# A change to a kernel

A Trainium2 kernel in raw Bass. Each change is traced through the code before it is run; then its result is given, and at the end why.

## The inputs

From the reference program:

~~~python
kernel_name = 'mk_conv_attn_hybrid_d2_conv_nchw512_r2_d289b2'
~~~

The reference program's inputs, by name, type and shape:

~~~text
x: float32 [8, 256, 32, 32]
L0_conv_norm_w: float32 [256]
L0_conv_norm_b: float32 [256]
L0_conv_qkv_w: float32 [768, 256]
L0_conv_qkv_b: float32 [768]
L0_conv_proj_w: float32 [256, 256]
L0_conv_proj_b: float32 [256]
L1_attn_W_K: float32 [256, 256]
L1_attn_b_K: float32 [256]
L1_attn_W_Q: float32 [256, 256]
L1_attn_b_Q: float32 [256]
L1_attn_W_V: float32 [256, 256]
L1_attn_b_V: float32 [256]
L1_attn_W_O: float32 [256, 256]
L1_attn_b_O: float32 [256]
L1_ffn_expert_sel: float32 [32, 256]
L1_ffn_keys: float32 [32, 256, 64]
L1_ffn_values: float32 [32, 64, 256]
~~~

## The kernel

This version passes the check below. Parts that the changes do not touch are left out, as marked.

~~~python
from contextlib import ExitStack
import numpy as np
import concourse.bass as bass
from concourse import mybir
ACT = mybir.ActivationFunctionType
ALU = mybir.AluOpType
AX_X = mybir.AxisListType.X
F32 = mybir.dt.float32
F32R = mybir.dt.float32r
BF16 = mybir.dt.bfloat16
P = 128
HALF = 512
HEADS_PER_GROUP = 4
MASKED = -1.0e30
def spread(main, side):
    out, done = [], 0
    for n, step in enumerate(main):
        out.append(step)
        upto = len(side) * (n + 1) // len(main)
        out += side[done:upto]
        done = upto
    return out
class Steps:
    def __init__(self, tiles, halves, channel_tiles, expert_tiles):
        self.tiles, self.halves, self.groups, self.experts = tiles, halves, channel_tiles, expert_tiles
    def qk(self, st, g, halves=None):
        out = []
        for hf in range(self.halves) if halves is None else halves:
            out += [("qk", st, g, "q", hf), ("qk", st, g, "k", hf), ("stack", st, g, hf)]
# ... lines 30 to 70 stand in the diff
LINKS = {"gn": 11, "norm": 1, "lna": 1, "lnb": 5, "logits": 5}
N_CONSTS = 15
def events(steps):
    kinds = {}
    def add(kind, key):
        kinds.setdefault(kind, {})[key] = len(kinds.get(kind, {})) + 1
    turn = {"one": 0, "two": 0}
# ... lines 78 to 80 left out
    for s in steps:
        kind = s[0]
        add(kind, s)
        if kind in ("gn", "qk", "v", "out", "lna", "lnb", "logits", "turn", "up"):
# ... lines 85 to 88 left out
        if kind in ("top", "row"):
            use("two", s)
        if kind in ("norm", "down"):
# ... lines 92 to 107 stand in the diff
    PH = HALF // P
    G = HEADS_PER_GROUP
    HD = P // G
    MID = 3 * HD
    ET = E * H // P
    EPT = P // H
# ... lines 114 to 120 stand in the diff
    EVENTS = {name: events(steps) for name, steps in SECTIONS.items()}
    class Section:
        def __init__(self, name, it=None):
# ... lines 124 to 127 left out
        def value(self, kind, n):
            before = {"first": [], "head": ["first"], "body": ["first", "head"], "last": ["first", "head"]}
            n += sum(self.total(b, kind) for b in before[self.name])
            if self.name == "body":
                return (self.it - 1) * self.total("body", kind) + n
            if self.name == "last":
                return (B - 1) * self.total("body", kind) + n
            return n
        def wait(self, eng, semaphore, kind, n, each=1):
            value = self.value(kind, n)
            if isinstance(value, int) and value <= 0:
                return
            if self.name == "body" and n + self.total("first", kind) + self.total("head", kind) <= 0:
                assert kind == "up"
                return
            eng.wait_ge(semaphore, value * each)
        def bank(self, u):
            return next((b, self.no[b][u]) for b in ("one0", "one1", "two0", "two1") if u in self.no.get(b, {}))
    def cols(st, i):
        return P * (i + 1) if st else T
    def first(st, hf, k):
# ... lines 149 to 154 stand in the diff
        def sb(name, shape, dt=F32):
            return ctx.enter_context(nc.sbuf_tensor(name, shape, dt))
        def sem(name):
            return ctx.enter_context(nc.semaphore(name))
        w_hi = sb("w_hi", [P, 8, CT, C], F32R)
        w_lo = sb("w_lo", [P, 8, CT, C], F32R)
        bias = sb("bias", [P, 8, CT])
# ... lines 162 to 167 left out
        mask_kq = sb("mask_kq", [P, P], BF16)
        mean_w = sb("mean_w", [P, P])
        block_w = sb("block_w", [P, P])
# ... lines 171 to 196 stand in the diff
        rtmp = squares[:, 0, :]
        w_tok = squares[:, 0, 0:TT * E].rearrange("p (i e) -> p i e", e=E)
        rest = squares[:, 1, 0:TT * (E + 8)].rearrange("p (i e) -> p i e", e=E + 8)
        gated = probs[:, 0, :, :]
        gate_bc = probs[:, 1, :, :]
        ps_two = ctx.enter_context(nc.psum_tensor("ps_two", [P, 2, T], F32))
# ... lines 203 to 208 stand in the diff
        weights_hi = sem("weights_hi")
        weights_lo = sem("weights_lo")
        x_loaded = sem("x_loaded")
        bank_full = {b: sem(f"{b}_full") for b in ("one0", "one1", "two0", "two1")}
        bank_read = {b: sem(f"{b}_read") for b in ("one0", "one1", "two0", "two1")}
        squared_read = sem("squared_read")
        offsets = sem("offsets")
        linked = sem("linked")
# ... lines 217 to 233 stand in the diff
        sel_exp = sem("sel_exp")
        gates = sem("gates")
        gates_out = sem("gates_out")
        gate_in = [sem(f"gate_in{n}") for n in range(RING)]
        expert_in = [sem(f"expert_in{n}") for n in range(RING)]
        downed = sem("downed")
        stored = sem("stored")
        def f(ap):
            return ap.bitcast(F32)
        def run(eng, emit):
            emit(Section("first"), None)
            emit(Section("head"), 0)
            with eng.Fori(1, B) as it:
                emit(Section("body", it), it)
            emit(Section("last"), B)
        block = ctx.enter_context(nc.Block())
        @block.sync
        def _(sp):
            sp.dma_start(x_in[:, :, :], x[0].rearrange("(k p) t -> p k t", p=P)).then_inc(x_loaded, 16)
            sp.dma_start(probs[:, :, :, :].rearrange("p a g t -> p (a g t)"),
                         mats.rearrange("p m k c -> p (m k c)")).then_inc(weights_in, 16)
            sp.dma_start(bias[:, :, :], vecs).then_inc(weights_in, 16)
            sp.dma_start(gnw[:, :, :], norm_wb).then_inc(weights_in, 16)
            sp.dma_start(sel_w[:, :, :], sel_t).then_inc(weights_in, 16)
            def emit(sec, it):
                def hold(semaphore, kind, n, each=1):
                    sec.wait(sp, semaphore, kind, n, each)
                    sp.sem_inc(passed, 1)
# ... lines 262 to 322 stand in the diff
                        where = out[B - 1:B] if sec.name == "last" else out[bass.ds(it - 1, 1)]
                        sp.dma_start(where.rearrange("a (k p) t -> p (a k) t", p=P)[:, :, half(hf)],
                                     x_res[:, :, half(hf)]).then_inc(stored, 16)
            run(sp, emit)
            last = Section("last")
            last.wait(sp, gates_out, "turn", 1, 16 * TT)
            last.wait(sp, stored, "down", NH, 16)
        @block.gpsimd
        def _(pool):
            pool.memset(ident[:], 0.0).then_inc(consts, 1)
            pool.memset(ident_bf[:], 0.0).then_inc(consts, 1)
            pool.memset(minus_bf[:], 0.0).then_inc(consts, 1)
# ... lines 335 to 337 left out
            pool.memset(mean_w[:], 1.0 / C).then_inc(consts, 1)
# ... lines 339 to 350 left out
                               channel_multiplier=1).then_inc(consts, 1)
            pool.wait_ge(consts, 14)
# ... lines 353 to 358 stand in the diff
                (lh, ll), (rh, rl) = lhs, rhs
                pe.matmul(acc, lh, rh, start=start, stop=False)
                pe.matmul(acc, lh, rl, start=False, stop=False)
                return pe.matmul(acc, ll, rh, start=False, stop=stop)
            def parts(m, k, lo, hi):
                return w_hi[:, m, k, lo:hi], w_lo[:, m, k, lo:hi]
            def acts(k, lo, hi):
                return act_hi[:, k, lo:hi], act_lo[:, k, lo:hi]
            def emit(sec, it):
                def bank(u):
                    b, n = sec.bank(u)
                    sec.wait(pe, bank_read[b], b, n - 1)
                    return (ps_one if b[:3] == "one" else ps_two)[:, int(b[3]), :]
                def filled(mm, u):
                    mm.then_inc(bank_full[sec.bank(u)[0]], 1)
# ... lines 374 to 379 stand in the diff
                    n = 2 if wide else G
# ... lines 381 to 390 stand in the diff
                                  probs[:, sec.no["mix"][s] % 2, j, a:HALF],
                                  start=(k == 0), stop=(k == last_tile(st, hf)))
                def sums(s):
                    _, st, g, hf, k, _ = s
                    a = first(st, hf, k)
                    for j in range(G):
                        mm = pe.matmul(ps_acc[HD * j:HD * j + HD, 1, a:HALF], ones32[:],
                                       probs[:, sec.no["mix"][s] % 2, j, a:HALF],
                                       start=(k == 0), stop=(k == last_tile(st, hf)))
                    mm.then_inc(mixed, 1)
                def times_down(hf, j):
                    m = hf * ET + j
                    read(("up", hf, j))
                    if j == 0:
                        sec.wait(pe, acc_read, "acc", sec.no["acc"][("down", hf)] - 1)
# ... lines 406 to 408 left out
                    mm.then_inc(downed, 1)
                for s in sec.steps:
                    kind = s[0]
                    if kind == "gn":
                        sec.wait(pe, gn_stats, "gn", sec.no["gn"][s])
                        filled(pe.matmul(bank(s)[:, 0:2 * CT], block_w[:],
                                         small[:, 0, :, :].rearrange("p k s -> p (k s)"),
# ... lines 416 to 423 stand in the diff
                        for k in range(CT):
                            mm = split(acc, parts(m, k, P * g, P * g + P),
                                       acts(k, HALF * hf, HALF * hf + HALF), k == 0, k == CT - 1)
                        filled(mm, s)
                    elif kind == "v":
                        _, st, n = s
                        acc = bank(s)
                        for i in range(2):
                            at = (2 * n + i) * P
                            for k in range(CT):
                                mm = split(acc[:, C * i:C * i + C], acts(k, at, at + P),
                                           parts(4 * st + 2, k, 0, C), k == 0, k == CT - 1)
# ... lines 436 to 444 stand in the diff
                            c1 = min(c0 + HALF, n_keys)
                            diag = st == 1 and c1 == n_keys
                            mm = pe.matmul(acc[:, c0:c1], q_st[0:MID, g, j, P * i:P * i + P],
                                           k_st[0:MID, g, j, c0:c1], start=True, stop=not diag)
                            if diag:
# ... lines 450 to 467 stand in the diff
                        for n in range(G // per):
                            if n == G // per // 2 and k > 0:
# ... lines 470 to 472 left out
                            for j in range(per * n, per * n + per):
                                at = acc[:, HALF * (j % per):HALF * (j % per) + HALF]
# ... lines 475 to 479 left out
                            filled(mm, u)
                        if k > 0:
# ... lines 482 to 493 stand in the diff
                                       acts(k, HALF * hf, HALF * hf + HALF), k == 0, k == CT - 1)
                        filled(mm, s)
                    elif kind == "lna":
                        _, ln, hf = s
# ... lines 498 to 503 left out
                    elif kind == "lnb":
                        sec.wait(pe, squared, "lnb", sec.no["lnb"][s])
# ... lines 506 to 517 left out
                    elif kind == "turn":
                        sec.wait(pe, gates, "logits", 0)
# ... lines 520 to 524 left out
                        filled(mm, s)
                    elif kind == "up":
# ... lines 527 to 533 stand in the diff
                                           start=(k == 0), stop=(k == CT - 1))
                        filled(mm, s)
# ... lines 536 to 545 left out
        def _(act):
# ... lines 547 to 551 left out
            def emit(sec, it):
# ... lines 553 to 556 left out
                def read(u):
                    b, n = sec.bank(u)
                    sec.wait(act, bank_read[b], b, n)
                def done(ins, u):
                    ins.then_inc(bank_read[sec.bank(u)[0]], 1)
# ... lines 562 to 566 left out
                for s in sec.steps:
                    kind = s[0]
                    if kind == "gn":
                        gn_seen += 1
                        sec.wait(act, gn_var, "gn", gn_seen)
# ... lines 572 to 604 stand in the diff
                        _, st, g, hf, k, wide = s
                        a = first(st, hf, k)
                        n = sec.no["mix"][s]
                        sec.wait(act, mixed, "mix", n - 2)
                        if n <= 2 and sec.name == "body":
                            sec.wait(act, acc_read, "acc", sec.no["acc"][("down", NH - 1)])
                        per = 2 if wide else 1
                        for i in range(G // per):
                            acc = full(s + (i,)).rearrange("p (g t) -> p g t", g=per)
                            done(act.activation(probs[:, n % 2, per * i:per * i + per, a:HALF], acc[:, :, a:HALF],
# ... lines 615 to 621 stand in the diff
                        _, ln, hf = s
                        read(s)
                        n = lnb_seen
                        sec.wait(act, squared_read, "lnb", n)
                        act.activation(squares[:, :, :], xn[:, :, half(hf)], ACT.Square).then_inc(squared, 1)
                    elif kind == "lnb":
                        _, ln, hf = s
                        lnb_seen += 1
                        read(s)
                        sec.wait(act, xn_ready, "lnb", lnb_seen - 1)
                        inverse_root(rstd[:], var_sb[:],
                                     sec.value("gn", gn_seen) + sec.value("lnb", lnb_seen), ln_root)
                        if ln == 0:
                            sec.wait(act, xn_ready, "lnb", lnb_seen)
                            act.copy(act_hi[:, :, half(hf)], xn[:, :, half(hf)]).then_inc(acts_hi, 1)
# ... lines 637 to 641 left out
        def _(dve):
# ... lines 643 to 653 left out
            def emit(sec, it):
# ... lines 655 to 658 left out
                def read(u):
                    b, n = sec.bank(u)
                    sec.wait(dve, bank_read[b], b, n)
                def done(ins, u):
                    ins.then_inc(bank_read[sec.bank(u)[0]], 1)
                links = [0]
                def link(ins):
                    links[0] += 1
                    ins.then_inc(linked, 1)
                    sec.wait(dve, linked, "link", links[0])
# ... lines 669 to 673 left out
                for s in sec.steps:
                    kind = s[0]
                    if kind == "gn":
# ... lines 677 to 683 left out
                        for k in range(CT):
                            ins = dve.bn_aggr(mv[:, k, :], st6[:, k, :, :].rearrange("p h s -> p (h s)"))
# ... lines 686 to 696 left out
                        dve.tensor_scalar(small[:, 4, :, 0], small[:, 3, :, 1], 1e-5, None,
                                          ALU.add).then_inc(gn_var, 1)
                        sec.wait(dve, gn_root, "gn", n)
                        refine(small[:, 5, :, 0], small[:, 4, :, 0], small[:, 5, :, 1])
                        link(dve.tensor_tensor(small[:, 6, :, 0], small[:, 5, :, 0], gnw[:, 0, :], ALU.mult))
                        dve.tensor_tensor(small[:, 6, :, 1], small[:, 2, :, 0], small[:, 6, :, 0],
                                          ALU.mult).then_inc(linked, 1)
                        links[0] += 1
                        sec.wait(dve, linked, "link", links[0])
# ... lines 706 to 743 stand in the diff
                                                 op0=ALU.add, op1=ALU.subtract).then_inc(att_lo, 1)
                    elif kind == "out":
                        _, st, hf, ct = s
                        acc = full(s)
                        before = x_res if st else x_in
                        if st == 0 and sec.name == "body":
                            sec.wait(dve, stored, "down", hf + 1, 16)
                        done(dve.scalar_tensor_tensor(out=x_res[:, ct, half(hf)], in0=acc,
                                                      scalar=bias[:, 4 * st + 3, ct:ct + 1],
                                                      in1=before[:, ct, half(hf)], op0=ALU.add, op1=ALU.add), s)
                    elif kind == "lna":
                        _, ln, hf = s
# ... lines 756 to 760 left out
                    elif kind == "lnb":
                        _, ln, hf = s
# ... lines 763 to 766 left out
                        sec.wait(dve, ln_root, "lnb", n)
# ... lines 768 to 776 left out
                    elif kind == "logits":
# ... lines 778 to 781 left out
                        for i in range(TT):
                            ins = dve.max(top8[:, i, :], pad_sel[:, i, 0:E])
                        link(ins)
                        link(dve.memset(top8[:, :, 2:8], -1.0))
                        dve.sem_inc(passed, 1)
                        for i in range(TT):
                            ins = dve.match_replace(rest[:, i, :], top8[:, i, :], pad_sel[:, i, :], 0.0)
# ... lines 789 to 793 left out
                    elif kind == "up":
                        _, hf, j = s
# ... lines 796 to 802 stand in the diff
                    elif kind == "down":
                        hf = s[1]
                        sec.wait(dve, downed, "up", (hf + 1) * ET)
                        dve.tensor_tensor(x_res[:, 0, half(hf)], ps_acc[:, 0, :], x_res[:, 0, half(hf)], ALU.add)
                        dve.tensor_tensor(x_res[:, 1, half(hf)], ps_acc[:, 1, :], x_res[:, 1, half(hf)],
                                          ALU.add).then_inc(acc_read, 1)
# ... lines 809 to 812 left out
def kernel(**inputs):
# ... lines 814 to 816 left out
    B, C, Hh, Ww = a["x"].shape
    T = Hh * Ww
    CT = C // P
# ... lines 820 to 823 left out
    mats = [qkv[:, n].reshape(C, C).T for n in range(3)] + [a["L0_conv_proj_w"].T]
    mats += [a["L1_attn_W_" + n] for n in "QKVO"]
    vecs = [qkv_b[:, n].reshape(C) for n in range(3)] + [a["L0_conv_proj_b"]]
    vecs += [a["L1_attn_b_" + n] for n in "QKVO"]
    keys = a["L1_ffn_keys"]
    E, _, H = keys.shape
    ET = E * H // P
    def by_partition(m):
        return np.moveaxis(m.reshape(m.shape[:-1] + (CT, P)), -1, 0)
    arrays = {
        "x_in_dram": a["x"].reshape(B, C, T),
        "mats_dram": np.stack(mats).reshape(8, CT, P, C).transpose(2, 0, 1, 3),
# ... lines 836 to 843 stand in the diff
    args = [nc.dram_tensor(n, v.shape, mybir.dt.from_np(v.dtype), kind="ExternalInput").ap()
            for n, v in arrays.items()]
    out = nc.dram_tensor("out_dram", (B, C, T), F32, kind="ExternalOutput").ap()
    w_dram = nc.dram_tensor("gates_dram", (E, T), F32, kind="Internal").ap()
# ... lines 848 to 850 left out
~~~

## The check

Each version is built for the chip and then run in the instruction-level simulator with its race detector on. The run must end, and the outputs must be finite and agree with the reference within bounds. A version can fail by a data race, a semaphore race, a deadlock, NaN or inf, wrong values, a read of memory that it has not written, or a refusal by the build. The simulator fills memory that was never written with NaN and refuses most reads of bytes that still belong to an earlier tile.

## Change 1, to the kernel above

~~~diff
--- before.py
+++ after.py
@@ -30,41 +30,50 @@
         return out
     def v(self, st):
         return [("v", st, n) for n in range(self.tiles // 2)]
-    def top(self, st, g):
+    def top(self, st, g, hf):
+        per_half = self.tiles // self.halves
         out = []
         for j in range(HEADS_PER_GROUP):
-            out += [("top", st, g, j, i) for i in range(self.tiles)] + [("row", st, g, j)]
+            out += [("top", st, g, j, i) for i in range(per_half * hf, per_half * (hf + 1))] + [("row", st, g, j, hf)]
         return out
-    def mix(self, st, g, hf, wide):
+    def mix(self, st, g, hf, wide, late=()):
         last = self.tiles // self.halves * (hf + 1) if st else self.tiles
-        return [("mix", st, g, hf, k, wide) for k in range(last)] + [("norm", st, g, hf)]
+        steps = [("mix", st, g, hf, k, wide) for k in range(last)]
+        return steps[:2] + list(late) + steps[2:] + [("norm", st, g, hf)]
     def out(self, st, hf):
         return [("out", st, hf, ct) for ct in range(self.groups)]
     def first(self):
-        return [("gn",), ("split",)] + self.qk(0, 0)
+        return [("gn",), ("split", 0), ("split", 1)] + self.qk(0, 0) + self.v(0)[:2]
     def experts_of(self, tops):
         ups = [("up", hf, j) for hf in range(self.halves) for j in range(self.experts)]
-        cut = self.experts
         steps = spread(ups, tops) if tops else ups
-        at = steps.index(("up", 0, cut - 1)) + 1
+        at = steps.index(("up", 0, self.experts - 1)) + 1
         return steps[:at] + [("down", 0)] + steps[at:] + [("down", 1)]
     def batch(self, experts):
-        tops = self.top(0, 0) + self.top(0, 1)
+        tops = self.top(0, 0, 0) + self.top(0, 0, 1) + self.top(0, 1, 0) + self.top(0, 1, 1)
+        steps = self.v(0)[2:] + self.qk(0, 1)
         if experts:
-            steps = [("turn",)] + self.v(0) + self.qk(0, 1) + tops[:4] + self.experts_of(tops[4:])
+            steps += tops[:10] + [("turn",)] + tops[10:14] + self.experts_of(tops[14:])
         else:
-            steps = self.v(0) + spread(self.top(0, 0), self.qk(0, 1)) + self.top(0, 1)
-        steps += self.mix(0, 0, 0, True) + self.mix(0, 0, 1, True) + self.mix(0, 1, 0, True)
-        steps += spread(self.mix(0, 1, 1, True)[:-1],
-                        self.out(0, 0) + [("lna", 0, 0), ("lnb", 0, 0)] + self.qk(1, 0, [0]))
-        steps += [("norm", 0, 1, 1)] + self.out(0, 1) + [("lna", 0, 1), ("lnb", 0, 1)] + self.qk(1, 0, [1])
-        steps += self.v(1)[:2] + spread(self.top(1, 0), self.v(1)[2:] + self.qk(1, 1))
-        steps += spread(self.mix(1, 0, 0, False) + self.mix(1, 0, 1, False), self.top(1, 1))
-        steps += spread(self.mix(1, 1, 0, True), [("gn",)])
-        steps += spread(self.mix(1, 1, 1, True)[:-1], self.out(1, 0) + [("lna", 1, 0), ("lnb", 1, 0)])
-        steps += [("norm", 1, 1, 1)] + self.out(1, 1)
-        ahead = self.qk(0, 0)
-        steps += [("split",), ("lna", 1, 1)] + ahead[:3] + [("lnb", 1, 1)] + ahead[3:] + [("logits",)]
+            steps += tops
+        steps += self.mix(0, 0, 0, True)
+        steps += self.mix(0, 0, 1, True, [("fin", 0, 0, 0)])
+        steps += self.mix(0, 1, 0, True, [("fin", 0, 0, 1)])
+        main = self.mix(0, 1, 1, True, [("fin", 0, 1, 0)] + self.out(0, 0))[:-1]
+        side = [("lna", 0, 0), ("lnb", 0, 0)] + self.qk(1, 0, [0]) + self.top(1, 0, 0)
+        side = side[:15] + self.v(1)[:2] + side[15:]
+        steps += main[:5] + spread(main[5:], side) + [("norm", 0, 1, 1)]
+        steps += self.qk(1, 1, [0]) + [("fin", 0, 1, 1)] + self.out(0, 1) + [("lna", 0, 1)]
+        main = self.mix(1, 0, 0, False)
+        steps += spread(main[:2], self.top(1, 1, 0)) + [("lnb", 0, 1)] + main[2:]
+        steps += self.qk(1, 0, [1]) + [("fin", 1, 0, 0)] + self.v(1)[2:] + self.qk(1, 1, [1])
+        steps += spread(self.mix(1, 1, 0, False), self.top(1, 0, 1))
+        steps += spread(self.mix(1, 0, 1, False, [("fin", 1, 1, 0)]), self.top(1, 1, 1))
+        main = self.mix(1, 1, 1, True, [("fin", 1, 0, 1), ("gn",)] + self.out(1, 0))[:-1]
+        side = [("lna", 1, 0), ("lnb", 1, 0), ("split", 0)] + self.qk(0, 0, [0])
+        steps += main[:5] + spread(main[5:], side) + [("norm", 1, 1, 1), ("fin", 1, 1, 1)] + self.out(1, 1)
+        v, ahead = self.v(0)[:2], self.qk(0, 0, [1])
+        steps += [("lna", 1, 1), v[0], ("split", 1), ("lnb", 1, 1), v[1]] + ahead + [("logits",)]
         return steps
     def last(self):
         return [("turn",)] + self.experts_of([])
@@ -92,16 +101,15 @@
             add("acc", s)
         if kind == "split" or kind == "lnb" and s[1] == 0:
             add("acts", s)
-        if kind == "stack" and s[3] == 0:
-            add(f"stacks{s[2]}", s[:3])
-            add("stacks", s[:3])
+        if kind == "stack":
+            add(f"stacks{s[2]}{s[3]}", s[:3])
         for n in range(LINKS.get(kind, 0)):
             add("link", s + (n,))
     return kinds
-def kernel_body(nc: bass.Bass, x, mats, vecs, norm_wb, sel_t, keys_t, values, out, w_dram):
+def kernel_body(nc: bass.Bass, x, mats, vecs, norm_wb, sel_t, experts, out, w_dram):
     B, C, T = x.shape
     E = sel_t.shape[2]
-    H = values.shape[0] // E
+    H = experts.shape[0] * P // E
     CT = C // P
     NH = T // HALF
     TT = T // P
@@ -114,7 +122,7 @@
     RING = 4
     SCALE = float(HD) ** -0.5
     NORM_GROUP = C // 32
-    STACK = 16 * 6 * NH
+    STACK = 16 * 3
     assert NH == 2 and ET * NH % RING == 0
     plan = Steps(TT, NH, CT, ET)
     SECTIONS = {"first": plan.first(), "head": plan.batch(False), "body": plan.batch(True), "last": plan.last()}
@@ -149,6 +157,9 @@
         return max(0, P * (k - PH * hf)) if st else 0
     def last_tile(st, hf):
         return (PH * (hf + 1) if st else TT) - 1
+    def last_mix(sec, s):
+        _, st, g, hf = s
+        return next(m for m in sec.no["mix"] if m[1:5] == (st, g, hf, last_tile(st, hf)))
     def half(hf):
         return slice(HALF * hf, HALF * hf + HALF)
     with ExitStack() as ctx:
@@ -171,26 +182,27 @@
         ones32 = sb("ones32", [P, HD])
         x_in = sb("x_in", [P, CT, T])
         x_res = sb("x_res", [P, CT, T])
-        xg = sb("xg", [P, CT, T])
+        xt = sb("xt", [P, CT, HALF])
         xn = sb("xn", [P, CT, T])
         act_hi = sb("act_hi", [P, CT, T], F32R)
         act_lo = sb("act_lo", [P, CT, T], F32R)
-        nat_hi = sb("nat_hi", [P, 2, T], F32R)
-        nat_lo = sb("nat_lo", [P, 2, T], F32R)
-        q_st = sb("q_st", [P, CT, G, T], F32R)
-        k_st = sb("k_st", [P, CT, G, T], F32R)
+        nat = sb("nat", [P, 4, T], F32R)
+        stacks = sb("stacks", [P, 2, CT, G, T], F32R)
+        q_st, k_st = stacks[:, 0, :, :, :], stacks[:, 1, :, :, :]
         v_sb = sb("v_sb", [P, TT, C])
         probs = sb("probs", [P, 2, G, HALF])
         squares = sb("squares", [P, CT, HALF])
         tops = sb("tops", [P, G, TT], BF16)
         rsum = sb("rsum", [P, HALF])
+        o_sb = sb("o_sb", [P, HALF])
         var_sb = sb("var_sb", [P, HALF])
         rstd = sb("rstd", [P, HALF])
         st6 = sb("st6", [P, CT, NH, 6])
         mv = sb("mv", [P, CT, 2])
         small = sb("small", [P, 8, CT, 2])
-        keys_sb = sb("keys_sb", [P, RING, CT, P])
-        vals_sb = sb("vals_sb", [P, RING, C])
+        expert_sb = sb("expert_sb", [P, RING, CT * P + C])
+        keys_sb = expert_sb[:, :, 0:CT * P].rearrange("p r (k c) -> p r k c", k=CT)
+        vals_sb = expert_sb[:, :, CT * P:CT * P + C]
         pad_sel = sb("pad_sel", [P, TT, E + 8])
         top8 = sb("top8", [P, TT, 8])
         w_turn = sb("w_turn", [P, NH, P])
@@ -203,6 +215,7 @@
         ps_one = ctx.enter_context(nc.psum_tensor("ps_one", [P, 2, HALF], F32))
         ps_acc = ctx.enter_context(nc.psum_tensor("ps_acc", [P, 2, HALF], F32))
         passed = sem("passed")
+        passed_too = sem("passed_too")
         consts = sem("consts")
         fills = sem("fills")
         weights_in = sem("weights_in")
@@ -217,17 +230,20 @@
         gn_stats = sem("gn_stats")
         gn_var = sem("gn_var")
         gn_root = sem("gn_root")
-        xg_ready = sem("xg_ready")
+        xt_ready = sem("xt_ready")
         logged = sem("logged")
         ln_root = sem("ln_root")
         xn_ready = sem("xn_ready")
         acts_hi = sem("acts_hi")
         acts_lo = sem("acts_lo")
         nat_hi_ready = sem("nat_hi_ready")
-        stacked = [[sem(f"stacked{g}_{j}") for j in range(G)] for g in range(CT)]
+        stacked = [[[sem(f"stacked{g}_{hf}_{j}") for j in range(G)] for hf in range(NH)] for g in range(CT)]
+        v_ready = sem("v_ready")
         row_ready = sem("row_ready")
         mixed = sem("mixed")
         acc_read = sem("acc_read")
+        out_read = sem("out_read")
+        att_ready = sem("att_ready")
         att_hi = sem("att_hi")
         att_lo = sem("att_lo")
         squared = sem("squared")
@@ -262,61 +278,32 @@
                 def read(u):
                     b, n = sec.bank(u)
                     hold(bank_read[b], b, n)
-                def load_expert(m):
-                    j = m % ET
-                    sp.dma_start(keys_sb[:, m % RING, :, :], keys_t[:, j, :, :]).then_inc(expert_in[m % RING], 16)
-                    sp.dma_start(vals_sb[:, m % RING, :], values[P * j:P * j + P, :]).then_inc(expert_in[m % RING], 16)
-                def load_gates(m):
-                    hf, j = divmod(m, ET)
-                    for e in range(EPT):
-                        row = w_dram[EPT * j + e:EPT * j + e + 1, HALF * hf:HALF * hf + HALF]
-                        sp.dma_start(gate_bc[H * e:H * e + H, m % RING, :],
-                                     bass.AP(row.tensor, row.offset, [[0, H], [1, HALF]])
-                                     ).then_inc(gate_in[m % RING], 16)
                 for s in sec.steps:
                     if s[0] == "stack":
                         _, st, g, hf = s
                         read(("qk", st, g, "q", hf))
                         read(("qk", st, g, "k", hf))
-                        if hf == 0:
-                            norms = sec.no.get("acc", {})
-                            if ("norm", st, g, NH - 1) in norms and (st or sec.name == "head"):
-                                back = 4 if st else 99
-                                n = norms[("norm", st, g, NH - 1)] - back
-                            elif sec.name == "body" and g:
-                                n = 0
-                            else:
-                                n = norms.get(("norm", 1, g, NH - 1), 0)
-                            hold(acc_read, "acc", n)
+                        if st:
+                            hold(acc_read, "acc", sec.no["acc"][("norm", 0, g, NH - 1)])
+                        elif g == 0 and sec.name != "first":
+                            hold(acc_read, "acc", sec.no["acc"][("norm", 1, g, NH - 1)])
+                        elif sec.name == "body":
+                            hold(acc_read, "acc", 0)
                         for j in range(G):
                             rows = slice(HD * j, HD * j + HD)
-                            for stack, n, parts in ((q_st, 0, (nat_hi, nat_hi, nat_lo)),
-                                                    (k_st, 1, (nat_hi, nat_lo, nat_hi))):
-                                for quad, part in enumerate(parts):
-                                    sp.dma_start(f(stack[HD * quad:HD * quad + HD, g, j, half(hf)]),
-                                                 f(part[rows, n, half(hf)])).then_inc(stacked[g][j], 16)
+                            for quad, pair in enumerate((slice(0, 4, 2), slice(0, 4, 3), slice(1, 3, 1))):
+                                sp.dma_start(f(stacks[HD * quad:HD * quad + HD, :, g, j, half(hf)]),
+                                             f(nat[rows, pair, half(hf)])).then_inc(stacked[g][hf][j], 16)
                     if s == ("out", 0, NH - 1, CT - 1):
                         read(s)
                         sp.dma_start(x_in[:, :, :],
                                      x[bass.ds(next_batch(it, B), 1)].rearrange("a (k p) t -> p (a k) t", p=P)
                                      ).then_inc(x_loaded, 16)
                     if s[0] == "turn":
-                        for m in range(RING):
-                            load_expert(m)
                         read(s)
                         for i in range(TT):
                             sp.dma_start(w_dram[:, P * i:P * i + P],
                                          w_turn[E * (i % PH):E * (i % PH) + E, i // PH, :]).then_inc(gates_out, 16)
-                        hold(gates_out, "turn", sec.no["turn"][s], 16 * TT)
-                        hold(acc_read, "acc", 0)
-                        for m in range(RING):
-                            load_gates(m)
-                    if s[0] == "up":
-                        m = s[1] * ET + s[2]
-                        if 1 <= m and m - 1 + RING < NH * ET:
-                            hold(downed, "up", m)
-                            load_expert(m - 1 + RING)
-                            load_gates(m - 1 + RING)
                     if s[0] == "down":
                         hf = s[1]
                         hold(acc_read, "acc", sec.no["acc"][s])
@@ -353,6 +340,33 @@
             pool.affine_select(out=blocks, in_=blocks, compare_op=ALU.is_ge, fill=0.0, base=NORM_GROUP - 1,
                                pattern=[[NORM_GROUP, P // NORM_GROUP], [0, NORM_GROUP]],
                                channel_multiplier=-1).then_inc(consts, 1)
+            def emit(sec, it):
+                def hold(semaphore, kind, n, each=1):
+                    sec.wait(pool, semaphore, kind, n, each)
+                    pool.sem_inc(passed_too, 1)
+                def load_expert(m):
+                    pool.dma_start(expert_sb[:, m % RING, :], experts[m % ET]).then_inc(expert_in[m % RING], 16)
+                def load_gates(m):
+                    hf, j = divmod(m, ET)
+                    row = w_dram[EPT * j:EPT * j + EPT, half(hf)]
+                    pool.dma_start(gate_bc[:, m % RING, :],
+                                   bass.AP(row.tensor, row.offset, [[T, EPT], [0, H], [1, HALF]])
+                                   ).then_inc(gate_in[m % RING], 16)
+                for s in sec.steps:
+                    if s[0] == "turn":
+                        hold(acc_read, "acc", 0)
+                        for m in range(RING):
+                            load_expert(m)
+                        hold(gates_out, "turn", sec.no["turn"][s], 16 * TT)
+                        for m in range(RING):
+                            load_gates(m)
+                    if s[0] == "up":
+                        m = s[1] * ET + s[2]
+                        if 1 <= m and m - 1 + RING < NH * ET:
+                            hold(downed, "up", m)
+                            load_expert(m - 1 + RING)
+                            load_gates(m - 1 + RING)
+            run(pool, emit)
         @block.tensor
         def _(pe):
             def split(acc, lhs, rhs, start, stop):
@@ -374,6 +388,12 @@
                 def read(u):
                     b, n = sec.bank(u)
                     sec.wait(pe, bank_read[b], b, n)
+                def maxima(s):
+                    _, st, g, j, hf = s
+                    u = ("top", st, g, j, PH * hf + PH - 1)
+                    others = [("top", st, g, j, i) for i in range(PH * hf, PH * hf + PH - 1)]
+                    others = [o for o in others if sec.bank(o)[0] != sec.bank(u)[0]]
+                    return others[-1:] + [u]
                 def times_values(s):
                     _, st, g, hf, k, wide = s
                     a = first(st, hf, k)
@@ -381,10 +401,10 @@
                     read(s + (n - 2,))
                     read(s + (n - 1,))
                     if k == 0:
-                        if g == 0 and hf == 0 and wide:
-                            read(("v", st, TT // 2 - 2))
-                            read(("v", st, TT // 2 - 1))
+                        if g == 0:
+                            sec.wait(pe, v_ready, "v", sec.no["v"][("v", st, (last_tile(st, hf) - 1) // 2)])
                         sec.wait(pe, acc_read, "acc", sec.no["acc"][("norm", st, g, hf)] - 1)
+                        sec.wait(pe, out_read, "norm", sec.no["norm"][("norm", st, g, hf)] - 1)
                     for j in range(G):
                         c = P * g + HD * j
                         pe.matmul(ps_acc[HD * j:HD * j + HD, 0, a:HALF], v_sb[:, k, c:c + HD],
@@ -416,8 +436,8 @@
                                          start=True, stop=True), s)
                     elif kind == "qk":
                         _, st, g, w, hf = s
-                        key = ("lnb", 0, hf) if st else ("split",)
-                        if key in sec.no["acts"] and not (st == 0 and g == 1):
+                        key = ("lnb", 0, hf) if st else ("split", hf)
+                        if g == 0:
                             sec.wait(pe, acts_lo, "acts", sec.no["acts"][key])
                         acc = bank(s)
                         m = 4 * st + "qk".index(w)
@@ -436,9 +456,10 @@
                         filled(mm, s)
                     elif kind == "top":
                         _, st, g, j, i = s
-                        if i == 0:
-                            n = sec.no.get(f"stacks{g}", {}).get(("stack", st, g), 0) if (st or g) else 0
-                            sec.wait(pe, stacked[g][j], f"stacks{g}", n, STACK)
+                        if i % PH == 0:
+                            for hf in [i // PH] if st else range(NH) if i == 0 else []:
+                                n = sec.no[f"stacks{g}{hf}"][("stack", st, g)] if st or g else 0
+                                sec.wait(pe, stacked[g][hf][j], f"stacks{g}{hf}", n, STACK)
                         acc = bank(s)
                         n_keys = cols(st, i)
                         for c0 in range(0, n_keys, HALF):
@@ -450,18 +471,18 @@
                                 mm = pe.matmul(acc[:, c1 - P:c1], ident_bf[:], mask_qk[:], start=False, stop=True)
                         filled(mm, s)
                     elif kind == "row":
-                        _, st, g, j = s
-                        read(("top", st, g, j, TT - 2))
-                        read(("top", st, g, j, TT - 1))
-                        acc = bank(s)
-                        for i in range(TT):
+                        _, st, g, j, hf = s
+                        for u in maxima(s):
+                            read(u)
+                        acc = bank(s)
+                        for i in range(PH * hf, PH * hf + PH):
                             mm = pe.matmul(acc[MID:MID + 1, P * i:P * i + P], tops[:, j, i:i + 1], minus_bf[:],
                                            start=True, stop=True)
                         filled(mm, s)
                     elif kind == "mix":
                         _, st, g, hf, k, wide = s
-                        if hf == 0 and k == 0:
-                            sec.wait(pe, row_ready, "row", sec.no["row"][("row", st, g, G - 1)])
+                        if k == 0:
+                            sec.wait(pe, row_ready, "row", sec.no["row"][("row", st, g, G - 1, hf)])
                         a = first(st, hf, k)
                         diag = st == 1 and k >= PH * hf
                         per = 2 if wide else 1
@@ -482,12 +503,11 @@
                             sums(("mix", st, g, hf, k - 1, wide))
                     elif kind == "norm":
                         _, st, g, hf = s
-                        key = next(m for m in sec.no["mix"] if m[1:5] == (st, g, hf, last_tile(st, hf)))
-                        times_values(key)
-                        sums(key)
+                        times_values(last_mix(sec, s))
+                        sums(last_mix(sec, s))
                     elif kind == "out":
                         _, st, hf, ct = s
-                        sec.wait(pe, att_lo, "norm", sec.no["norm"][("norm", st, CT - 1, hf)])
+                        sec.wait(pe, att_lo, "fin", sec.no["fin"][("fin", st, CT - 1, hf)])
                         acc = bank(s)
                         for k in range(CT):
                             mm = split(acc, parts(4 * st + 3, k, P * ct, P * ct + P),
@@ -527,7 +547,7 @@
                         _, hf, j = s
                         m = hf * ET + j
                         r = m % RING
-                        pe.wait_ge(expert_in[r], (sec.value("turn", 0) * (NH * ET // RING) + m // RING + 1) * 32)
+                        pe.wait_ge(expert_in[r], (sec.value("turn", 0) * (NH * ET // RING) + m // RING + 1) * 16)
                         acc = bank(s)
                         for k in range(CT):
                             mm = pe.matmul(acc, keys_sb[:, r, k, :], xn[:, k, half(hf)],
@@ -572,33 +592,34 @@
                         inverse_root(small[:, 5, :, 0], small[:, 4, :, 0],
                                      sec.value("gn", gn_seen) + sec.value("lnb", lnb_seen), gn_root)
                     elif kind == "split":
-                        sec.wait(act, xg_ready, "gn", sec.no["gn"][("gn",)])
+                        hf = s[1]
+                        sec.wait(act, xt_ready, "split", sec.no["split"][s])
                         if sec.name != "first":
-                            read(("out", 1, NH - 1, CT - 1))
-                        act.copy(act_hi[:, :, :], xg[:, :, :]).then_inc(acts_hi, 1)
+                            read(("out", 1, hf, CT - 1))
+                        act.copy(act_hi[:, :, half(hf)], xt[:, :, :]).then_inc(acts_hi, 1)
                     elif kind == "qk":
                         _, st, g, w, hf = s
                         acc = full(s)
                         if w == "q":
                             other = 1 - g
-                            n = sec.no[f"stacks{g}"][("stack", st, g)]
-                            before = {(0, 0): ("stacks1", 2), (0, 1): ("stacks0", 0),
-                                      (1, 0): ("stacks1", 1), (1, 1): ("stacks0", 1)}[(st, g)]
-                            if sec.name == "first":
-                                before = ("stacks1", 0)
+                            n = {(0, 0): 2, (0, 1): 0, (1, 0): 1, (1, 1): 1}[(st, g)] if sec.name != "first" else 0
                             for j in range(G):
-                                sec.wait(act, stacked[other][j], *before, STACK)
+                                sec.wait(act, stacked[other][hf][j], f"stacks{other}{hf}", n, STACK)
                         m = 4 * st + "qk".index(w)
-                        act.activation(nat_hi[:, "qk".index(w), half(hf)], acc, ACT.Identity,
+                        act.activation(nat[:, 2 * "qk".index(w), half(hf)], acc, ACT.Identity,
                                        bias=bias[:, m, g:g + 1]).then_inc(nat_hi_ready, 1)
                     elif kind == "v":
                         _, st, n = s
                         done(act.copy(v_sb[:, 2 * n:2 * n + 2, :].rearrange("p i c -> p (i c)"), full(s)), s)
+                        b, number = sec.bank(s)
+                        sec.wait(act, bank_read[b], b, number)
+                        act.sem_inc(v_ready, 1)
                     elif kind == "row":
-                        _, st, g, j = s
+                        _, st, g, j, hf = s
                         b, n = sec.bank(s)
                         full(s)
-                        done(act.copy(q_st[MID:MID + 1, g, j, :], ps_two[MID:MID + 1, int(b[3]), :]), s)
+                        done(act.copy(q_st[MID:MID + 1, g, j, half(hf)],
+                                      ps_two[MID:MID + 1, int(b[3]), half(hf)]), s)
                         sec.wait(act, bank_read[b], b, n)
                         act.sem_inc(row_ready, 1)
                     elif kind == "mix":
@@ -615,7 +636,12 @@
                                                 ACT.Exp, scale=SCALE), s + (i,))
                     elif kind == "norm":
                         _, st, g, hf = s
-                        sec.wait(act, acc_read, "acc", sec.no["acc"][s])
+                        sec.wait(act, mixed, "mix", sec.no["mix"][last_mix(sec, s)])
+                        sec.wait(act, att_ready, "norm", sec.no["norm"][s] - 1)
+                        act.copy(o_sb[:], ps_acc[:, 0, :]).then_inc(out_read, 1)
+                    elif kind == "fin":
+                        _, st, g, hf = s
+                        sec.wait(act, att_ready, "norm", sec.no["norm"][("norm",) + s[1:]])
                         act.activation(act_hi[:, g, half(hf)], rsum[:], ACT.Identity,
                                        bias=bias[:, 4 * st + 2, g:g + 1]).then_inc(att_hi, 1)
                     elif kind == "lna":
@@ -706,38 +732,46 @@
                         dve.tensor_tensor(small[:, 7, :, 0], gnw[:, 1, :], small[:, 6, :, 1],
                                           ALU.subtract).then_inc(offsets, 1)
                         sec.wait(dve, offsets, "gn", n)
+                    elif kind == "split":
+                        hf = s[1]
+                        n = sec.no["split"][s]
+                        sec.wait(dve, acts_lo, "acts", sec.no["acts"][s] - 1)
                         for k in range(CT):
-                            ins = dve.tensor_scalar(xg[:, k, :], x_in[:, k, :], small[:, 6, k, 0:1],
+                            ins = dve.tensor_scalar(xt[:, k, :], x_in[:, k, half(hf)], small[:, 6, k, 0:1],
                                                     small[:, 7, k, 0:1], ALU.mult, ALU.add)
-                        ins.then_inc(xg_ready, 1)
-                    elif kind == "split":
+                        ins.then_inc(xt_ready, 1)
+                        sec.wait(dve, xt_ready, "split", n)
                         sec.wait(dve, acts_hi, "acts", sec.no["acts"][s])
-                        sec.wait(dve, xg_ready, "gn", sec.no["gn"][("gn",)])
-                        dve.tensor_tensor(act_lo[:, :, :], xg[:, :, :], f(act_hi[:, :, :]),
+                        dve.tensor_tensor(act_lo[:, :, half(hf)], xt[:, :, :], f(act_hi[:, :, half(hf)]),
                                           ALU.subtract).then_inc(acts_lo, 1)
                     elif kind == "qk":
                         _, st, g, w, hf = s
-                        m, n = 4 * st + "qk".index(w), "qk".index(w)
+                        m, n = 4 * st + "qk".index(w), 2 * "qk".index(w)
                         acc = full(s)
                         sec.wait(dve, nat_hi_ready, "qk", sec.no["qk"][s])
-                        done(dve.scalar_tensor_tensor(out=nat_lo[:, n, half(hf)], in0=acc, scalar=bias[:, m, g:g + 1],
-                                                      in1=f(nat_hi[:, n, half(hf)]), op0=ALU.add,
+                        done(dve.scalar_tensor_tensor(out=nat[:, n + 1, half(hf)], in0=acc, scalar=bias[:, m, g:g + 1],
+                                                      in1=f(nat[:, n, half(hf)]), op0=ALU.add,
                                                       op1=ALU.subtract), s)
                     elif kind == "top":
                         _, st, g, j, i = s
                         acc = full(s)
-                        if i == 0:
-                            sec.wait(dve, row_ready, "row", sec.no["row"][("row", st, g, j)] - G)
+                        if i % PH == 0:
+                            sec.wait(dve, row_ready, "row", sec.no["row"][("row", st, g, j, i // PH)] - G)
                         done(dve.reduce_max(tops[:, j, i:i + 1], acc[:, 0:cols(st, i)], AX_X), s)
                     elif kind == "norm":
                         _, st, g, hf = s
-                        key = next(m for m in sec.no["mix"] if m[1:5] == (st, g, hf, last_tile(st, hf)))
-                        sec.wait(dve, mixed, "mix", sec.no["mix"][key])
-                        sec.wait(dve, att_lo, "norm", sec.no["norm"][s] - 1)
-                        link(dve.reciprocal(rsum[:], ps_acc[:, 1, :]))
-                        dve.tensor_tensor(rsum[:], ps_acc[:, 0, :], rsum[:], ALU.mult).then_inc(acc_read, 1)
+                        sec.wait(dve, mixed, "mix", sec.no["mix"][last_mix(sec, s)])
+                        sec.wait(dve, att_lo, "fin", sec.no["norm"][s] - 1)
+                        dve.tensor_copy(rsum[:], ps_acc[:, 1, :]).then_inc(acc_read, 1)
                         sec.wait(dve, acc_read, "acc", sec.no["acc"][s])
-                        sec.wait(dve, att_hi, "norm", sec.no["norm"][s])
+                        link(dve.reciprocal(rsum[:], rsum[:]))
+                        sec.wait(dve, out_read, "norm", sec.no["norm"][s])
+                        dve.tensor_tensor(rsum[:], o_sb[:], rsum[:], ALU.mult).then_inc(att_ready, 1)
+                    elif kind == "fin":
+                        _, st, g, hf = s
+                        n = sec.no["fin"][s]
+                        sec.wait(dve, att_ready, "norm", n)
+                        sec.wait(dve, att_hi, "fin", n)
                         dve.scalar_tensor_tensor(out=act_lo[:, g, half(hf)], in0=rsum[:],
                                                  scalar=bias[:, 4 * st + 2, g:g + 1],
                                                  in1=f(act_hi[:, g, half(hf)]),
@@ -796,7 +830,7 @@
                         m = hf * ET + j
                         acc = full(s)
                         r = m % RING
-                        dve.wait_ge(gate_in[r], (sec.value("turn", 0) * (NH * ET // RING) + m // RING + 1) * 16 * EPT)
+                        dve.wait_ge(gate_in[r], (sec.value("turn", 0) * (NH * ET // RING) + m // RING + 1) * 16)
                         sec.wait(dve, downed, "up", m + 1 - RING)
                         done(dve.scalar_tensor_tensor(out=gated[:, r, :], in0=acc, scalar=0.0,
                                                       in1=gate_bc[:, r, :], op0=ALU.max, op1=ALU.mult), s)
@@ -836,8 +870,9 @@
         "vecs_dram": by_partition(np.stack(vecs)),
         "norm_dram": by_partition(np.stack([a["L0_conv_norm_w"], a["L0_conv_norm_b"]])),
         "sel_dram": a["L1_ffn_expert_sel"].T.reshape(CT, P, E).transpose(1, 0, 2),
-        "keys_dram": keys.transpose(1, 0, 2).reshape(CT, P, ET, P).transpose(1, 2, 0, 3),
-        "values_dram": a["L1_ffn_values"].reshape(E * H, C),
+        "experts_dram": np.concatenate(
+            [keys.transpose(1, 0, 2).reshape(CT, P, ET, P).transpose(2, 1, 0, 3).reshape(ET, P, C),
+             a["L1_ffn_values"].reshape(ET, P, C)], axis=2),
     }
     arrays = {n: np.ascontiguousarray(v) for n, v in arrays.items()}
     nc = bacc.Bacc("TRN2", target_bir_lowering=False, num_devices=1)
~~~

### Trace

1. The hunks in order.
- Step lists: `top` and `row` by half, `v(0)[:2]` ahead, `split` by half, new `fin`, `turn` later.
- `events`: `stacks{g}{hf}`. Arguments: `experts`. `STACK = 48`. `last_mix`.
- Buffers: `xt`, `nat`, `stacks`, `o_sb`, `expert_sb`.
- Semaphores: `passed_too`, `xt_ready`, `stacked[g][hf][j]`, `v_ready`, `out_read`, `att_ready`.
- SP: stacking by 3 paired DMAs; expert and gate loads move to the GpSimd queue.
- PE: `maxima`, `v_ready`, `out_read`, waits by half.
- ACT: split, qk, v, row, norm, fin. DVE: gn, split, qk, top, norm, fin, up. Host: `experts_dram`.

2. Space. `xg` (8192 bytes per partition) goes, `xt` (4096) and `o_sb` (2048) come. `nat`, `stacks` and `expert_sb` equal what they replace, so the total falls by 2048.

3. Stack contents. The `nat` slots are q hi 0, q lo 1, k hi 2, k lo 3. `slice(0,4,2)` gives 0,2; `slice(0,4,3)` gives 0,3; `slice(1,3,1)` gives 1,2. So q receives hi,hi,lo and k receives hi,lo,hi, as before. Three DMAs per j and half make 48, which is `STACK`. Waiting for the full multiple is what the Trainium skill's DMA page asks for.

4. Does ACT overwrite `nat` under a stack DMA? Per half the order is (0,1),(1,0),(1,1),(0,0). The predecessors are (0,0) of the previous section (`stacks0`, n=0), (0,1) (`stacks1`, 1), (1,0) (`stacks0`, 1) and (1,1) (`stacks1`, 2). The table `{(0,0): 2, (0,1): 0, (1,0): 1, (1,1): 1}` matches. DVE writes the lo slots behind `nat_hi_ready`.

5. Do stack DMAs overwrite `q_st`/`k_st` in use? Stage 1 holds on norm (0,g,1). Stage 0 group 0 holds on norm (1,0,1), seventh of the head, after `mix(1,0,1)`. Body (0,1) holds on everything before the section. Each norm's `acc_read` follows its last `mixed`, and the tops precede it on PE.

6. Tops before stacked data? Stage 0 waits both halves at i=0. Stage 1 waits half 0 at i=0 and half 1 at i=4. For (0,0) n=0 covers the previous section, which holds both halves. `tops[:, j, i]` is rewritten after row number minus 4; the same j and half recurs only at multiples of 4 back, so it is covered. `maxima` takes the last top in each of the two `two` banks.

7. `v_sb`. In a batch the numbers are ("v",0,2)=1, ("v",0,3)=2, v(1)=3..6, v(0)[:2]=7,8. Stage 0 waits 2, stage 1 half 0 waits 4, half 1 waits 6. Does `v(1)[:2]` overwrite tiles 0..3 while `mix(0,1,1)` reads them? The side list has 27 entries over 6 mixes, with cuts at 4,9,13,18. The v entries at 15 and 16 follow mix k=5, in which PE issued values for k=4. ACT copies only after the later PE fill, and the TensorE page says matmuls complete in program order. Tiles 0..3 are free.

8. `ps_acc`. DVE reads bank 1 and ACT reads bank 0, so those two do not collide. PE's k=0 waits `acc_read` and `out_read`. `times_down` waits only `acc_read`: can it overtake ACT's read of bank 0 after norm (1,1,1)? It first does `read(("up", hf, j))`, a DVE increment, and DVE waited `out_read` in that norm. That chain closes the question.

9. `rsum` and `o_sb`. ACT waits `att_ready` n-1 before writing `o_sb`. DVE waits `att_lo` as fin n-1 before writing `rsum`. Norm order is 000,001,010,011,100,110,101,111, and each fin stands before the next norm in the same order, so neither a cycle nor a miscount follows. The DVE copy, reciprocal and product are joined by `acc_read`, `link` and `att_ready`. The one `link` agrees with `"norm": 1`.

10. `act_hi`/`act_lo`. fin (1,0,0) overwrites half 0 after qk(1,0,[0]), v(1)[:2] and qk(1,1,[0]), all issued before `mix(1,0,0)`. fin (1,0,1) follows qk and v of half 1. Split hf reads `("out", 1, hf, CT - 1)` first; split 0 sits after out(1,0,1), since `main[5:]` begins with that step. Group 1 qk and v without a wait stand behind a group 0 qk of the same half that waited.

11. `xt`. DVE waits `acts_lo` one below; the earlier `acts_hi` wait covers ACT's read. The numbers are split 0=3 and split 1=4 in a batch, 1 and 2 in first. The `small` slots hold until the next gn.

12. GpSimd loads. Do the gates land in `probs[:, 1]` while mixes read it? `hold(acc_read, "acc", 0)` comes first. `expert_sb` slots are free by the same wait, later by `downed`. One DMA per slot gives 16 for both waits. `gates_out` now gates the pool, and its reads of `w_dram` follow. The next write of `w_turn` or `w_dram` is behind `gate_in` through DVE's ups.

13. Is the gate load legal? The source `[[T, EPT], [0, H], [1, HALF]]` names 128 rows of 512 in the right order for destination `[128, 512]`; a source may repeat bytes. The dimension counts differ (3 against 2), and element counts agree. The Trainium skill does not say whether a builder demands equal shapes, so this stays a risk.

14. Later `turn`. `w_tok` lies in `squares`. Between `logits` and `turn` stand only v, qk and tops, none of which writes `squares` in the printed lines. Host layout: (ET,P,CT·P) joined to values (ET,P,C) agrees with the views `keys_sb` and `vals_sb`.

15. No fault was found. The riskiest new access is ACT's `o_sb` read of `ps_acc` bank 0 against the expert downs, closed by `sec.wait(dve, out_read, "norm", ...)` ahead of DVE's ups. The gate load's shape and the omitted lines leave some doubt. The forecast is a pass.

Verdict before the run: it passes the check (chance of passing: 82 in 100).

### Result

The version failed with a semaphore race.

~~~text
SemaphoreRace: DVE (I-9302) waits for semaphore $166 stored >= 16, which can be met by SP (I-311) (incremented it to 16) and also by SP (I-320) (incremented it to 32): on hardware the wait may pass after either.
~~~

## Trying a fix

In the first `body` pass, `sec.wait(dve, stored, "down", hf + 1, 16)` with `hf` 0 asks for 16. SP I-311 is likely the half 0 store and I-320 the half 1 store. DVE finishes both downs before this wait, so I-320 is ordered neither after the wait nor after I-311's increment. Formerly SP issued expert and gate loads between the stores. Their arrival, awaited by PE and DVE before down 1, likely also proved the first store complete. Moving `load_expert` and `load_gates` from SP to `pool` broke that chain. The wait must count both stores, or the second must await the first. Counting `NH` stores is the single-line cure. The later batch's stores already follow DVE; the final SP wait counts `NH` too.

~~~diff
--- before.py
+++ after.py
@@ -782,5 +782,5 @@
                         before = x_res if st else x_in
                         if st == 0 and sec.name == "body":
-                            sec.wait(dve, stored, "down", hf + 1, 16)
+                            sec.wait(dve, stored, "down", NH, 16)
                         done(dve.scalar_tensor_tensor(out=x_res[:, ct, half(hf)], in0=acc,
                                                       scalar=bias[:, 4 * st + 3, ct:ct + 1],
~~~

The first body wait now asks for 32, which counts both stores in either completion order. Later stores need a later batch's `acc_read`, which DVE sends after this wait. No deadlock follows: both SP stores depend on downs that DVE has already finished, and neither needs the new output. Buffers and totals stay equal. A second fault from the moved loads, or in the left-out lines, may still appear, so the weight is on a pass with some doubt. Chance of passing: 77 in 100.

The patched version passed the check.

The run confirms that a wait for both stores satisfies the check; the patched version was not run on a chip. It cures the fault but orders more than needed: DVE's half 0 `out` now also awaits the half 1 store, an overlap given up. "The wait must count both stores, or the second must await the first" is too narrow: one semaphore per half at `stored = sem("stored")` would also do. The old protection was inferred.

## Why change 1 failed

An increment that a wait does not count, and that could meet the wait in place of one it counted, is safe only when ordered after the wait or after the increments that it counted; the half 1 store's increment met neither condition. Before the change, with ET (here 16) at least 4, the loads between the stores likely protected it: the Trainium skill's DMA page says that an increment lands after earlier writes from its engine. On a chip DVE could overwrite half 0 while one engine still reads it (not run).

The trace in hindsight. Step 12 stopped short, and so the forecast of a pass in step 15 was wrong. Step 12 tested the moved loads only at their new place ("Do the gates land in `probs[:, 1]` while mixes read it?") and never asked what their removal from SP's queue took away. No step visited `stored`, and step 1 named the move without it.

The printed SP code had the evidence: once the `if s[0] == "up"` block is gone, only `hold(acc_read, ...)`, which reports compute, stands between the two stores. Setting DVE's half 0 wait beside both increments would have shown the race.

Step 13's doubt about the gate load's shape is answered for build and simulator, since the patched version keeps that load.

To carry over. When DMAs move from one issuing queue to another, check each semaphore shared by the DMAs that stay: for every wait that leaves a later increment uncounted, show that this increment is ordered after that wait, or after the increments that the wait counts. A completion wait on the earlier DMA before the later one is issued is one way to get the second order.
